# A change to a kernel

A Trainium2 kernel in raw Bass. Each change is traced through the code before it is run; then its result is given, and at the end why.

## The inputs

From the reference program:

~~~python
kernel_name = 'mk_adj_ffn_d2_adj_r2_b4b8c9'
~~~

The reference program's inputs, by name, type and shape:

~~~text
x: float32 [4096, 256]
adj: float32 [4096, 4096]
L0_gnn_W: float32 [256, 256]
L0_gnn_b: float32 [256]
L0_ffn_Wg: float32 [256, 8]
L0_ffn_bg: float32 [8]
L0_ffn_W1: float32 [8, 256, 1024]
L0_ffn_b1: float32 [8, 1024]
L0_ffn_W2: float32 [8, 1024, 256]
L0_ffn_b2: float32 [8, 256]
L1_gnn_W: float32 [256, 256]
L1_gnn_b: float32 [256]
~~~

## The kernel

This version passes the check below. Parts that the changes do not touch are left out, as marked.

~~~python
import concourse.bass as bass
from concourse import mybir
P = 128
T = 4096
NT = T // P
D = 256
DC = D // P
F = 1024
FC = F // P
E = 8
G = 8
NG = NT // G
SWEEP = 1024
NS = T // SWEEP
OT = SWEEP // P
# ... lines 16 to 21 left out
SLOT = 256
SR = SLOT // P
OWN = E // SR
MAX_SLOTS = OWN + (2 * T + E * (SLOT - P - 1)) // SLOT
MAX_PAIRS = (MAX_SLOTS + 1) // 2
BLOCKS = 2 * MAX_PAIRS * SR
WS = 64.0
# ... lines 29 to 31 left out
F16 = mybir.dt.float16
# ... lines 33 to 36 left out
AX = mybir.AxisListType.X
ds = bass.ds
UNITS = 2 * E * DC
W2_UNIT0 = E * DC
# ... lines 41 to 43 left out
LAST_SLOT = 2 * MAX_PAIRS
# ... lines 45 to 48 left out
SUM_SCALE = 0.25
SUM2_SCALE = 1.0 / 512
W0C = D + 2 + E
class Steps:
    def __init__(self, eng, sem, base=0):
        self.eng, self.sem, self.base, self.n = eng, sem, base, 0
    def did(self, ins):
        ins.then_inc(self.sem, 1)
        self.n += 1
    def wait(self):
        self.eng.wait_ge(self.sem, self.base + self.n)
    def link(self, ins):
        self.did(ins)
        self.wait()
def program(nc, x, adjT, W0, b0, Wg, bg, W1, b1t, W2, b2, WL, bL, identity, upper, out):
    ln_rows = nc.dram_tensor("ln_rows", [T + P, ROW], F32, kind="Internal").ap()
    x_rows = nc.dram_tensor("x_rows", [T + P, D], F32, kind="Internal").ap()
    end = nc.sbuf_usable_end - 32
    bottom = -(-nc.sbuf_base // 64) * 64
    X_AT = (end - NT * D * 4) // 64 * 64
    W_AT = X_AT + NT * D * 4 - UNITS * 2 * 1024 * 2
    size = {F32: 4, F16: 2, I32: 4, I16: 2}
    class Region:
        def __init__(self, at, top):
            self.at, self.top = at, top
        def __call__(self, name, shape, dt):
            n = size[dt]
            for k in shape[1:]:
                n *= k
            t = nc.alloc_sbuf_tensor_at(name, shape, dt, offset=self.at)
            self.at += -(-n // 64) * 64
            assert self.at <= self.top, (name, self.at, self.top)
            return t
    keep = Region(bottom, W_AT)
    ident = keep("ident", [P, P], F32)
    ident16 = keep("ident16", [P, P], F16)
    before = keep("before", [P, P], F32)
    ones = keep("ones", [P, P], F32)
    before16 = keep("before16", [P, P], F16)
    ones16 = keep("ones16", [P, P], F16)
    zeros16 = keep("zeros16", [P, P], F16)
# ... lines 90 to 93 left out
    xg = keep("xg", [P, NT, E], F32)
# ... lines 95 to 132 left out
    root_warm = keep("root_warm", [P, 1], F32)
# ... lines 134 to 140 left out
    agg = work("agg", [P, NT, D], F32)
# ... lines 142 to 151 left out
    pb = [nc.alloc_psum_tensor(f"bank{i}", [P, 512], F32) for i in range(8)]
    sems = {}
    def sem(name):
        if name not in sems:
            sems[name] = nc.alloc_semaphore(name)
        return sems[name]
    def tile_stats(v, st, b, row):
        st.wait()
        st.did(v.memset(carry[:, 0:1], 0.0))
        st.did(v.bn_stats(stats[:, b, :], row))
    def norm_root(a, tag, turn):
        a.wait_ge(sem(tag + "var_ready"), turn + 1)
        a.activation(std[:, :], mv[:, :, 1], ACT.Sqrt, bias=eps_col[:, 0:1]).then_inc(sem(tag + "std_ready"), 1)
    def project(pe, dst, hi, lo, cols, w, width):
        k = 0
        for c in range(DC):
            for left, right in ((hi, 0), (lo, 0), (hi, 1)):
                last = pe.matmul(dst, left[:, c, cols], w[:, right, c, 0:width], start=(k == 0), stop=(k == 3 * DC - 1))
# ... lines 170 to 172 left out
        for _ in range(n):
# ... lines 174 to 177 left out
    feat0 = w("feat0", [P, NT, 2, D], F16)
# ... lines 179 to 182 left out
    rows_late = w("rows_late", [P, NT // 2, 2 * D], F16)
    w = Region(AFTER_AGG, W_AT)
    spent = w("spent", [P, SWEEP], F16)
    SUM_AT = w.at
    sum_hi = w("sum_hi", [P, DC, SWEEP], F16)
    sum_lo = w("sum_lo", [P, DC, SWEEP], F16)
    xn_ring = Region(SUM_AT, w.at)("xn_ring", [P, XN_RING, D], F32)
    SUMS_END = w.at
    stats0 = w("stats0", [P, NT, 6], F32)
    mv0 = w("mv0", [P, NT, 2], F32)
# ... lines 193 to 208 stand in the diff
    xn8 = w("xn8", [P, G, D], F32)
    w = Region(SUM_AT, SUMS_END)
    row_hot = [w(f"row_hot{i}", [P, HOTS, P], F16) for i in range(2)]
    blk_hot = [w(f"blk_hot{i}", [P, HOTS, BLOCKS], F16) for i in range(2)]
    chosen16 = [w(f"chosen16{k}", [P, NT, E], F16) for k in range(2)]
# ... lines 214 to 224 left out
    row = w("row", [P, 2, NT], F32)
# ... lines 226 to 241 left out
    w1_v = w1_flat.rearrange("p (h a t) f -> p a t h f", h=2, t=2)
    weights = [(ident[:, :], identity),
# ... lines 244 to 251 stand in the diff
              (b1_sb[:, :], b1t)]
    x_v = x.rearrange("(n p) d -> p n d", p=P)
# ... lines 254 to 256 left out
    other = lambda s: pb[4 * ((s + 1) % 2):4 * ((s + 1) % 2) + 4]
    late = other(NS - 1) + mine(NS - 1)
# ... lines 259 to 265 stand in the diff
    def unit_out(u, h):
        return w1_v[:, u, h, :, :]
    def unit_in(t):
        return unit_f[t][:, :].rearrange("p (h f) -> p h f", h=2)
    def middle_stage(u):
        return stage[(u - W2_UNIT0) % MIDDLE_RING]
# ... lines 272 to 275 left out
    def over_tiles(ap):
        return ap.unsqueeze(1).broadcast_to([P, NT, E])
    def over_experts(ap):
        return ap.unsqueeze(2).broadcast_to([P, NT, E])
    AHEAD = 4
    w = Region(WORK_AT, LATE_AT)
    rows = w("rows", [P, SR, ROW], F32)
    rows_end = w.at
    warm_row = Region(WORK_AT + 8192, LATE_AT)("warm_row", [P, D], F32)
    first_tokens = keep("first_tokens", [P, AHEAD * SR], I32)
    def gather(pool, indices, at):
        for r in range(SR):
# ... lines 288 to 309 stand in the diff
                    for dst, src in consts:
                        sp.dma_start(dst, src).then_inc(sem("consts_loaded"), 16)
            def store_x1(g):
                sp.wait_ge(sem("x1_ready"), (g + 1) * G)
                sp.dma_start(x_rows[g * G * P:(g + 1) * G * P, :].rearrange("(n p) d -> p n d", p=P), agg[:, g * G:(g + 1) * G, :]
                             ).then_inc(sem("x1_stored"), 16)
            def store_rows(g):
                sp.wait_ge(sem("rows_lo_ready"), (g + 1) * G)
# ... lines 318 to 320 left out
            def load_middle_unit(u):
                k = u - W2_UNIT0
                if k >= MIDDLE_RING:
                    sp.wait_ge(sem("middle_lo"), k - MIDDLE_RING + 1)
                sp.dma_start(middle_stage(u)[:, :].rearrange("p (f d) -> p f d", d=D), W2_u[k]
                             ).then_inc(sem(f"middle_loaded{k % MIDDLE_RING}"), 16)
            for k in range(4):
                sp.wait_ge(sem("adj_used"), 3 * NT + 29 + k + RING)
                sp.wait_ge(sem("deg_ready"), 3 * NT + 29 + k + RING)
# ... lines 330 to 342 left out
            for k in range(2):
                sp.wait_ge(sem(f"early_stored{k}"), 16 * (NT // 8))
            for k in range(UNITS - LATE_UNIT0):
                sp.dma_start(late_stage[k][:, :].rearrange("p (f d) -> p f d", d=D), W2_u[LATE_UNIT0 - W2_UNIT0 + k]
                             ).then_inc(sem("late_loaded"), 16)
            for u in range(W2_UNIT0 + 10, LATE_UNIT0):
                load_middle_unit(u)
            sp.wait_ge(sem("mix_ready"), 1)
            sp.dma_start(ln_rows[0:T, D:ROW].rearrange("(n p) d -> p n d", p=P), mix[:, :, :]
                         ).then_inc(sem("mix_stored"), 16)
            sp.wait_ge(sem("x1_stored"), 16 * NG)
            sp.wait_ge(sem("late_stored"), 16 * 2)
# ... lines 355 to 364 stand in the diff
            pool.iota(val_i[:, 0:NT // 2], [[P, NT // 2]], base=-T // 2, channel_multiplier=1).then_inc(sem("numbers_set"), 1)
            pool.iota(val_i[:, NT // 2:NT], [[P, NT // 2]], base=1, channel_multiplier=1).then_inc(sem("numbers_set"), 1)
# ... lines 367 to 369 left out
            pool.iota(slots_i[:, :], [[SLOT, 2 * MAX_PAIRS]], base=0, channel_multiplier=0).then_inc(sem("numbers_set"), 1)
            def split_row(n):
# ... lines 372 to 388 stand in the diff
                    pool.wait_ge(sem("x1_ready"), 2 * m + 2 - G)
                k = 2 * m % G
                pool.dma_start(x_ring[:, k:k + 2, :], x_v[:, 2 * m:2 * m + 2, :]).then_inc(sem(f"x_again{m % (G // 2)}"), 16)
            def low_row(n):
                pool.wait_ge(sem("rows_hi_ready"), n + 1)
                pool.tensor_tensor(place(n)[:, D:2 * D], xn8[:, n % G, :], place(n)[:, 0:D], ALU.subtract
                                   ).then_inc(sem("rows_lo_ready"), 1)
            def store_pair(n):
                pool.wait_ge(sem("rows_lo_ready"), n + 2)
# ... lines 398 to 406 stand in the diff
                low_row(n)
# ... lines 408 to 410 left out
            def split_middle(u):
                pool.wait_ge(sem("middle_hi"), 2 * (u - W2_UNIT0) + 2)
                pool.tensor_tensor(experts[:, u, 1, :], middle_stage(u)[:, :], experts[:, u, 0, :], ALU.subtract
# ... lines 414 to 434 left out
            gather(pool, first_tokens, 0)
# ... lines 436 to 442 stand in the diff
            def row_factors(g):
                at, tiles = PIECES[g]
                part = slice(at, at + tiles)
                v.wait_ge(sem(f"x_loaded{g}"), 16)
                st.wait()
                st.did(v.memset(carry[:, 0:1], 0.0))
                for n in range(at, at + tiles):
                    st.did(v.bn_stats(stats0[:, n, :], agg[:, n, :]))
                st.wait()
                for n in range(at, at + tiles):
                    st.did(v.bn_aggr(mv0[:, n, :], stats0[:, n, :]))
                st.wait()
                v.tensor_scalar(var[:, part], mv0[:, part, 1], EPS, None, ALU.add).then_inc(sem("n0_var_ready"), 1)
                v.wait_ge(sem("n0_std_ready"), g + 1)
                st.link(v.reciprocal(r[:, part], root[:, part]))
                st.link(v.tensor_tensor(t1[:, part], r[:, part], r[:, part], ALU.mult))
                st.link(v.tensor_tensor(t2[:, part], t1[:, part], var[:, part], ALU.mult))
                st.link(v.tensor_scalar(t1[:, part], t2[:, part], -0.5, 1.5, ALU.mult, ALU.add))
                st.link(v.tensor_tensor(t2[:, part], t1[:, part], r[:, part], ALU.mult))
                st.link(v.tensor_copy(r[:, part], t2[:, part]))
            def rows(g):
                at, tiles = PIECES[g]
                for n in range(at, at + tiles):
                    if n >= XN_RING:
# ... lines 467 to 476 stand in the diff
                    v.wait_ge(sem("sum_hi_ready"), s * 4 + k + 1)
                    v.scalar_tensor_tensor(out=sum_lo[:, c, ib * HALF_SWEEP:(ib + 1) * HALF_SWEEP], in0=mine(s)[k][:, :],
                                           scalar=SUM_SCALE, in1=sum_hi[:, c, ib * HALF_SWEEP:(ib + 1) * HALF_SWEEP],
                                           op0=ALU.mult, op1=ALU.subtract).then_inc(sem("sum_lo_ready"), 1)
            def take_rows(n):
                bank = other(n // OT + 1)[n % OT % 4]
                v.wait_ge(sem("agg_ps_ready"), n + 1)
                v.tensor_copy(tail[:, n, :], bank[:, D:W0C])
                v.tensor_copy(agg[:, n, :], bank[:, 0:D]).then_inc(sem("agg_taken"), 1)
            def centre_weights():
                v.wait_ge(sem("weights_loaded"), 16 * len(weights))
# ... lines 488 to 500 stand in the diff
            def split_w0():
                for k, ws in enumerate((w0s, wLs)):
                    v.wait_ge(sem("w_hi_ready"), k + 1)
                    v.scalar_tensor_tensor(out=ws[:, 1, :, 0:D], in0=w_f[:, k, :, :], scalar=WS, in1=ws[:, 0, :, 0:D],
                                           op0=ALU.mult, op1=ALU.subtract).then_inc(sem("w_lo_ready"), 1)
            def take_w0T():
                v.wait_ge(sem("w0T_ps_ready"), 1)
                v.tensor_copy(w0T[:, :, :].rearrange("p c n -> p (c n)"), pb[7][:, :]).then_inc(sem("w0T_ready"), 1)
            def split_w0g():
                v.wait_ge(sem("w0g_ps_ready"), 1)
                w0g = pb[7][:, 0:DC * E].rearrange("p (c e) -> p c e", c=DC)
                v.tensor_scalar(w0s[:, 0, :, D + 2:W0C], w0g, WS, None, ALU.mult).then_inc(sem("w0g_ready"), 1)
# ... lines 513 to 532 stand in the diff
                for dst, src in ((val, val_i), (count16, count_i), (spare, spare_i), (before16, before)):
                    v.tensor_copy(dst[:, :], src[:, :]).then_inc(sem("numbers_taken"), 1)
                for e in range(E):
                    v.memset(rev[:, e:e + 1], float(E - e)).then_inc(sem("numbers_taken"), 1)
                    v.memset(own_at[:, e:e + 1], float(P * e)).then_inc(sem("numbers_taken"), 1)
# ... lines 538 to 566 stand in the diff
                v.wait_ge(sem("deg_ready"), RING + 3 * NT + at + tiles)
                st.link(v.tensor_reduce(dg[:, part], degp[:, :, part].rearrange("p s j -> p j s"), AX, ALU.add))
                st.link(v.tensor_scalar(dg[:, part], dg[:, part], WS * FLAG * SUM_SCALE, None, ALU.mult))
# ... lines 570 to 585 left out
            def row_stats(n):
                st.wait()
# ... lines 588 to 590 left out
            def row_roots(g, meanwhile=None):
                part = slice(g * G, (g + 1) * G)
                st.wait()
                st.did(v.memset(carry[:, 1:2], 0.0))
                for b in range(G):
                    st.did(v.bn_aggr(mv[:, b, :], stats[:, b, :]))
                st.wait()
                v.tensor_scalar(ve[:, :], mv[:, :, 1], EPS, None, ALU.add).then_inc(sem("n1_var_ready"), 1)
                if meanwhile is not None:
                    meanwhile()
                v.wait_ge(sem("n1_std_ready"), g + 1)
                st.link(v.reciprocal(rstd[:, :], std[:, :]))
                st.link(v.tensor_tensor(nt1[:, :], rstd[:, :], rstd[:, :], ALU.mult))
                st.link(v.tensor_tensor(nt2[:, :], nt1[:, :], ve[:, :], ALU.mult))
                st.link(v.tensor_scalar(nt1[:, :], nt2[:, :], -0.5, 1.5, ALU.mult, ALU.add))
                st.link(v.tensor_tensor(r1[:, part], nt1[:, :], rstd[:, :], ALU.mult))
                if g:
                    v.scalar_tensor_tensor(out=shift1[:, part], in0=mv[:, :, 0], scalar=-1.0, in1=r1[:, part],
                                           op0=ALU.mult, op1=ALU.mult).then_inc(sem("shift_ready"), 1)
            def normalise(n):
# ... lines 611 to 616 stand in the diff
            for n in range(G):
                row_stats(n)
            row_roots(0)
# ... lines 620 to 643 left out
            st = Steps(v, sem("v_route"))
            v.wait_ge(sem("numbers_taken"), 4 + 2 * E)
            v.wait_ge(sem("xg_taken"), 1)
# ... lines 647 to 651 left out
            def pick(scores, best, one_hot):
# ... lines 653 to 656 left out
                st.wait()
                v.tensor_tensor(one_hot, key, over_experts(nearest[:, :]), ALU.is_equal).then_inc(sem("choice_ready"), 1)
# ... lines 659 to 663 left out
            st.wait()
            v.tensor_tensor(gap[:, :], gap_top, best[0][:, :], ALU.subtract).then_inc(sem("gap_ready"), 1)
# ... lines 666 to 670 left out
            st.wait()
# ... lines 672 to 690 left out
            st.wait()
            for k in range(2):
                st.did(v.tensor_single_scalar(blk_i[k], place_i[k], P.bit_length() - 1, ALU.arith_shift_right))
            st.wait()
# ... lines 695 to 697 left out
            st.wait()
            for k in range(2):
                st.did(v.tensor_copy(row[:, k, :], place_i[k]))
            st.wait()
# ... lines 702 to 706 left out
            for q in range(BATCHES):
# ... lines 708 to 714 left out
                if q == BATCHES // 2:
# ... lines 716 to 721 left out
                    st.wait()
# ... lines 723 to 731 left out
            st.wait()
            v.sem_inc(sem("tokens_ready"), 1)
            st.link(v.tensor_copy(slots_f, slots_i[:, :]))
            st.link(v.tensor_tensor(past, slots_f.unsqueeze(2).broadcast_to([P, 2 * MAX_PAIRS, E]),
                                    end_at[:, :].unsqueeze(1).broadcast_to([P, 2 * MAX_PAIRS, E]), ALU.is_ge))
            st.link(v.tensor_reduce(slots_f, past, AX, ALU.add))
            st.did(v.tensor_scalar(table[:, 0:2 * MAX_PAIRS], slots_f, float(E - 1), None, ALU.min))
            st.link(v.tensor_scalar(table[:, LAST_SLOT:LAST_SLOT + 1], end_at[:, E - 1:E], -1.0, None, ALU.add))
            st.link(v.tensor_single_scalar(table[:, LAST_SLOT:LAST_SLOT + 1], table[:, LAST_SLOT:LAST_SLOT + 1],
# ... lines 741 to 749 stand in the diff
                a.wait_ge(sem("n0_var_ready"), g + 1)
                a.activation(norm0[4][:, part], norm0[0][:, part], ACT.Sqrt).then_inc(sem("n0_std_ready"), 1)
            def high_row(n):
                a.wait_ge(sem("xn_ready"), n + 1)
                a.copy(feat0[:, n, 0, 0:LAST], xn_ring[:, n % XN_RING, 0:LAST]).then_inc(sem("hid_hi_ready"), 1)
            def add_degree(s, j):
                a.wait_ge(sem(f"adj_full{j % RING}"), (s * (NT // RING) + j // RING) * 16 + 16)
                a.wait_ge(sem("deg_ready"), s * NT + j + RING)
                a.activation(spent[:, :], adj_f[j % RING][:, :], ACT.Copy, accum_out=degp[:, s, j:j + 1]
                             ).then_inc(sem("deg_ready"), 1)
                if (s, j) in UNIT_AT:
                    u = UNIT_AT[s, j]
                    a.wait_ge(sem(f"unit_loaded{u % 2}"), u // 2 * 16 + 16)
                    a.mul(unit_out(u, 0), unit_in(u % 2), WS).then_inc(sem("unit_hi"), 1)
            def high_sums(s):
                a.wait_ge(sem("adj_used"), (s + 1) * NT + RING)
                if s:
                    a.wait_ge(sem("agg_ps_ready"), s * OT)
                for k in range(4):
                    ib, c = k // DC, k % DC
                    a.activation(sum_hi[:, c, ib * HALF_SWEEP:(ib + 1) * HALF_SWEEP], mine(s)[k][:, :], ACT.Copy,
                                 scale=SUM_SCALE).then_inc(sem("sum_hi_ready"), 1)
            def late_root(g):
                a.wait_ge(sem("n1_var_ready"), g + 1)
                a.activation(std[:, :], ve[:, :], ACT.Sqrt).then_inc(sem("n1_std_ready"), 1)
# ... lines 775 to 786 left out
            def take_tail(n):
                a.wait_ge(sem("x1_ready"), n + 1)
# ... lines 789 to 797 stand in the diff
                next_high_rows(min(NT, 4 + j * 4 // 3), min(NT, 4 + (j + 1) * 4 // 3))
                add_degree(0, j)
                if j == 23:
                    a.wait_ge(sem("b0_loaded"), 16)
                    for k, ws in enumerate((w0s, wLs)):
                        a.mul(ws[:, 0, :, 0:D], w_f[:, k, :, :], WS).then_inc(sem("w_hi_ready"), 1)
# ... lines 804 to 818 left out
            def high_middle(u):
# ... lines 820 to 823 left out
                a.mul(experts[:, u, 0, :], middle_stage(u)[:, :], WS).then_inc(sem("middle_hi"), 1)
                a.mul(middle_stage(u)[:, :], middle_stage(u)[:, :], WS).then_inc(sem("middle_hi"), 1)
# ... lines 826 to 848 left out
            a.wait_ge(sem("middle_lo"), LATE_UNIT0 - W2_UNIT0)
            a.wait_ge(sem("late_loaded"), 16 * (UNITS - LATE_UNIT0))
            for k in range(UNITS - LATE_UNIT0):
                a.mul(experts[:, LATE_UNIT0 + k, 0, :], late_stage[k][:, :], WS).then_inc(sem("late_hi"), 1)
        @block.tensor
        def _(pe):
            pe.sem_inc(sem("adj_used"), RING)
            def tile_sums(s, j):
                pe.wait_ge(sem(f"adj_full{j % RING}"), (s * (NT // RING) + j // RING) * 16 + 16)
                if s == 0:
                    pe.wait_ge(sem("hid_lo_ready"), j + 1 + 2)
                for h in range(2):
                    for c in range(DC):
                        for ib in range(IB):
                            last = pe.matmul(mine(s)[ib * DC + c][:, :], feat0[:, j, h, c * P:(c + 1) * P],
                                             adj_0[j % RING][:, ib * HALF_SWEEP:(ib + 1) * HALF_SWEEP],
                                             start=(j == 0 and h == 0), stop=(j == NT - 1 and h == 1))
                last.then_inc(sem("adj_used"), 1)
# ... lines 867 to 891 stand in the diff
                    for c in range(DC):
                        last = pe.matmul(pb[7][:, 0:E], ones[:, :], wg_sb[:, c, :], start=(c == 0), stop=(c == DC - 1))
                    last.then_inc(sem("wg_sum_ready"), 1)
                if j == 21:
                    pe.wait_ge(sem("b0_loaded"), 16)
                    pe.wait_ge(sem("wgc_ready"), 1)
                    for kc in range(DC):
# ... lines 899 to 932 stand in the diff
                        n = (s - 1) * OT + j - at
                        if j == at:
                            pe.wait_ge(sem("w_lo_ready"), 2)
                            pe.wait_ge(sem("pick_set"), 1)
                            pe.wait_ge(sem("sum_lo_ready"), s * 4)
                        if s < NS - 1:
                            pe.wait_ge(sem("agg_taken"), n + 1)
                        elif n >= 2 * OT + 4:
                            pe.wait_ge(sem("x1_ready"), n - 4 + 1)
                        rows_out(n, other(s)[n % OT % 4])
            pe.wait_ge(sem("x1_ready"), (NS - 1) * OT)
            keep_busy(pe, late[0], 16)
            for k in range(OT):
                pe.wait_ge(sem("sum_lo_ready"), (NS - 1) * 4 + k // 4 * DC + DC)
# ... lines 947 to 949 left out
            pe.wait_ge(sem("tail_taken"), OT)
# ... lines 951 to 955 left out
            pe.matmul(pb[1][:, 0:NT * E], ones16[:, :], chosen[1], start=False, stop=True).then_inc(sem("ranks_ready"), 1)
# ... lines 957 to 964 left out
    w.at = rows_end
# ... lines 966 to 977 left out
    with nc.Block(no_gpsimd_drain=True) as block:
        @block.sync
        def _(sp):
            sp.dma_start(b2_all[:, :, :].rearrange("p e n -> p (e n)"), b2.rearrange("(a e) n -> a (e n)", a=1).partition_broadcast(P)
                         ).then_inc(sem("b2_loaded"), 16)
            sp.wait_ge(sem("w2_parts"), UNITS - W2_UNIT0)
            for j in range(EARLY):
                sp.dma_start(adj_early[j][:, :], adj_v[j, :, 0:SWEEP]).then_inc(sem(f"adj_g_full{j}"), 16)
        @block.gpsimd
        def _(pool):
            pool.sem_inc(sem("y_free"), SR)
# ... lines 989 to 1005 left out
            last = pool.value_load(table[0:1, LAST_SLOT:LAST_SLOT + 1], min_val=2 * T // SLOT - 1, max_val=MAX_SLOTS - 1)
# ... lines 1007 to 1030 left out
        def _(pe):
            last_slot = pe.value_load(table[0:1, LAST_SLOT:LAST_SLOT + 1], min_val=2 * T // SLOT - 1, max_val=MAX_SLOTS - 1)
            def transposes(s):
                pe.wait_ge(sem("rows_loaded"), (s + 1) * (16 * SR))
                dst = pb[0][:, :].bitcast(F16).rearrange("p (h c n) -> p h c n", h=2, c=DC)
                for h in range(2):
                    for c in range(DC):
                        for r in range(SR):
                            last = pe.transpose(dst[:, h, c, r * P:(r + 1) * P],
# ... lines 1040 to 1045 left out
            def first_layer(s, e, q):
                pe.wait_ge(sem("act_f_ready"), s * FQ + q + 1)
                for k in range(2):
                    f = 2 * q + k
                    for mine_e, at, width in shares_of(e):
                        m = 0
                        for c in range(DC):
                            for wh, xh in ((0, 0), (0, 1), (1, 0)):
                                last = pe.matmul(pb[2 + q][:, k * SLOT + at:k * SLOT + at + width],
# ... lines 1055 to 1058 left out
            def second_layer(s, e, q):
                pe.wait_ge(sem("act_h_ready"), s * FQ + q + 1 + FQ)
                for k in range(2):
                    f = 2 * q + k
                    for ah, wh in ((0, 0), (0, 1), (1, 0)):
                        for r in range(SR):
                            last = pe.matmul(pb[6 + r][:, 0:D], act_h[:, ah, f, r * P:(r + 1) * P],
# ... lines 1066 to 1104 left out
        def _(a):
# ... lines 1106 to 1110 left out
            def gelus(s, e):
                for q in range(FQ):
                    a.wait_ge(sem("act_ps_ready"), s * FQ + q + 1)
                    a.wait_ge(sem("act_h_ready"), s * FQ + q + 1)
                    for k in range(2):
                        for mine_e, at, width in shares_of(e):
                            last = a.activation(act_f[q][:, k, at:at + width], pb[2 + q][:, k * SLOT + at:k * SLOT + at + width], ACT.Gelu,
# ... lines 1118 to 1125 left out
        def _(v):
# ... lines 1127 to 1141 left out
            def next_rows(s):
                e = experts_of(s)
                v.wait_ge(sem("rT_ps_ready"), s + 1)
                if e[0] is e[1]:
                    last = v.tensor_copy(gates[:, ds(s * SR, SR)], rows[:, :, ds(D + e[0], 1)].rearrange("p r a -> p (r a)"))
                else:
                    for r in range(SR):
                        last = v.tensor_copy(gates[:, s * SR + r:s * SR + r + 1], rows[:, r, D + e[r]:D + e[r] + 1])
# ... lines 1150 to 1156 left out
            def take_y(s):
# ... lines 1158 to 1160 left out
                for r in range(SR):
                    last = v.scalar_tensor_tensor(out=y_f[:, r, :], in0=pb[6 + r][:, 0:D], scalar=1.0 / WS,
# ... lines 1163 to 1227 left out
    scale = w("scale", [P, G], F32)
# ... lines 1229 to 1232 left out
    shift = w("shift", [P, G], F32)
# ... lines 1234 to 1255 left out
    assert sum(tiles for _, tiles in GROUPS) == NT
# ... lines 1257 to 1270 left out
    with nc.Block(no_gpsimd_drain=True) as block:
        @block.sync
        def _(sp):
# ... lines 1274 to 1298 left out
        def _(pool):
# ... lines 1300 to 1325 left out
        def _(v):
            v.sem_inc(sem("proj_ready"), 4)
            v.sem_inc(sem("x3_ready"), 2)
            def factors(st, tiles, tag, turn):
# ... lines 1330 to 1332 left out
                for b in range(tiles):
                    last = v.bn_aggr(mv[:, b, :], stats[:, b, :])
# ... lines 1335 to 1346 left out
            def low_sums(s):
                for k in range(halves(s) * DC):
                    ib, c = k // DC, k % DC
                    v.wait_ge(sem("agg_hi_ready"), sums_before(s) + k + 1)
                    v.scalar_tensor_tensor(out=agg_lo[:, c, ib * HALF_SWEEP:(ib + 1) * HALF_SWEEP], in0=mine(s)[k][:, :],
                                           scalar=SUM2_SCALE, in1=agg_hi[:, c, ib * HALF_SWEEP:(ib + 1) * HALF_SWEEP],
                                           op0=ALU.mult, op1=ALU.subtract).then_inc(sem("agg_lo_ready"), 1)
# ... lines 1354 to 1436 left out
        def _(a):
            def high_sums(s):
# ... lines 1439 to 1441 left out
                for k in range(halves(s) * DC):
                    ib, c = k // DC, k % DC
                    a.activation(agg_hi[:, c, ib * HALF_SWEEP:(ib + 1) * HALF_SWEEP], mine(s)[k][:, :], ACT.Copy,
                                 scale=SUM2_SCALE).then_inc(sem("agg_hi_ready"), 1)
# ... lines 1446 to 1463 left out
        def _(pe):
# ... lines 1465 to 1467 left out
            def tile_sums(s, j):
# ... lines 1469 to 1474 left out
                for h in range(2):
                    for c in range(DC):
                        for ib in range(halves(s)):
                            last = pe.matmul(mine(s)[ib * DC + c][:, :], feat[:, j, h, c * P:(c + 1) * P],
# ... lines 1479 to 1522 left out
~~~

## The check

Each version is built for the chip and then run in the instruction-level simulator with its race detector on. The run must end, and the outputs must be finite and agree with the reference within bounds. A version can fail by a data race, a semaphore race, a deadlock, NaN or inf, wrong values, a read of memory that it has not written, or a refusal by the build. The simulator fills memory that was never written with NaN and refuses most reads of bytes that still belong to an earlier tile. The race detector takes semaphore waits and drains, with what follows from them, as order. Queue order serves between TensorE's matmuls and transposes, except in the row-tile case below; on another engine it does not order a compute instruction's write after an earlier compute instruction's read, whatever the distance. It also counts as data races, when nothing orders them, two engines on one PSUM bank and 32-partition quadrant, reads included; two matmuls from different row tiles of one tiling mode into one bank and quadrant; and two Pool instructions in which different Q7 cores both read or both write the same 16 partitions, the cores being counted from each operand's start partition. A wait on an engine's compute instruction covers its earlier compute instructions. Most reads of SBUF or PSUM bytes last written under another tensor's name are refused, padding included.

## Change 1, to the kernel above

~~~diff
--- before.py
+++ after.py
@@ -193,16 +193,21 @@
     norm0 = [w(f"norm0{i}", [P, NT], F32) for i in range(5)]
     SHARED_AT = w.at
     unit_f = [w(f"unit_f{i}", [P, 1024], F32) for i in range(2)]
+    TURNED_AT = w.at
     w_f = w("w_f", [P, 2, DC, D], F32)
     w0_end = w("w0_end", [P, D], F32)
     wg_sb = w("wg_sb", [P, DC, E], F32)
-    wg_end = w("wg_end", [P, E], F32)
-    wgx = w("wgx", [P, DC, E], F32)
-    wgx16 = w("wgx16", [P, DC, 2, E], F16)
     wgc = w("wgc", [P, DC, E], F32)
     w0T = w("w0T", [P, DC, D], F32)
-    xT = [w(f"xT{i}", [P, 2, DC, P], F16) for i in range(2)]
+    w = Region(TURNED_AT, W_AT)
+    wg_turned = w("wg_turned", [P, E, D], F32)
+    TURN_AT = w.at
+    wg_rows = w("wg_rows", [P, D // 2, E], F32)
+    wg_total = w("wg_total", [P, E], F32)
+    w = Region(TURN_AT, W_AT)
     zrow = w("zrow", [P, ROW], F32)
+    PRODUCTS = 4
+    products = Region(TURN_AT, TURN_AT + D // 2 * E * 4)("products", [P, PRODUCTS, D], F32)
     w = Region(SHARED_AT, W_AT)
     x_ring = w("x_ring", [P, G, D], F32)
     rows_early = w("rows_early", [P, 4, 2 * D], F16)
@@ -244,8 +249,7 @@
                (w_f[:, 0, :, :], W0.rearrange("(c p) n -> p c n", p=P)),
                (w_f[:, 1, :, :], WL.rearrange("(c p) n -> p c n", p=P)),
                (w0_end[:, :], W0[D - 1:D, :].partition_broadcast(P)),
-               (wg_sb[:, :, :], Wg.rearrange("(c p) n -> p c n", p=P)),
-               (wg_end[:, :], Wg[D - 1:D, :].partition_broadcast(P))]
+               (wg_sb[:, :, :], Wg.rearrange("(c p) n -> p c n", p=P))]
     consts = [(before[:, :], upper),
               (bL_all[:, :], bL.rearrange("(a n) -> a n", a=1).partition_broadcast(P)),
               (bg_all[:, :], bg.rearrange("(a n) -> a n", a=1).partition_broadcast(P)),
@@ -259,7 +263,7 @@
     LAST = D - 1
     BIG = 3.0e38
     UNIT_AT = {}
-    for s, at in ((0, range(5, 30, 8)), (1, range(4, 30, 5)), (2, range(4, 30, 5))):
+    for s, at in ((0, range(12, 30, 12)), (1, range(4, 30, 4)), (2, range(4, 30, 4))):
         for j in at:
             UNIT_AT[s, j] = len(UNIT_AT)
     assert len(UNIT_AT) == W2_UNIT0 and NS == 4 and RING == G
@@ -288,22 +292,45 @@
             pool.indirect_dma_start(rows[:, r, :], None, ln_rows[:, :],
                                     bass.IndirectOffsetOnAxis(ap=indices[:, at + r:at + r + 1], axis=0)
                                     ).then_inc(sem("rows_loaded"), 16)
-    XT_FROM, XT_EACH, ROWS_OUT_AT, ROWS_OUT_LAST = 20, 3, 4, 20
-    PIECES = ((0, 2), (2, 6), (8, 8), (16, 8), (24, 8))
+    ROWS_OUT_AT = 20
+    PIECES = ((0, 4), (4, 4), (8, 8), (16, 8), (24, 8))
+    X_AFTER = {0: 1, 2: 2, 5: 3, 7: 4}
+    ROOT_BEFORE = {0: 0, 4: 1, 8: 2, 13: 3, 21: 4}
     with nc.Block(no_gpsimd_drain=True) as block:
         @block.sync
         def _(sp):
             def load_unit(u):
                 sp.wait_ge(sem("unit_lo"), u + 1)
                 sp.dma_start(unit_f[u % 2][:, :], W1_unit[u]).then_inc(sem(f"unit_loaded{u % 2}"), 16)
+            def load_x(g):
+                at, tiles = PIECES[g]
+                sp.dma_start(agg[:, at:at + tiles, :], x_v[:, at:at + tiles, :]).then_inc(sem(f"x_loaded{g}"), 16)
+            def load_gate_rows(h):
+                sp.dma_start(wg_rows[:, :, :].rearrange("p d e -> p (d e)"),
+                             Wg[h * (D // 2):(h + 1) * (D // 2), :].rearrange("(a d) e -> a (d e)", a=1).partition_broadcast(P)
+                             ).then_inc(sem("wg_rows_loaded"), 16)
+            load_x(0)
             for s in range(NS):
                 for j in range(NT):
                     sp.wait_ge(sem("adj_used"), s * NT + j + 1)
                     sp.wait_ge(sem("deg_ready"), s * NT + j + 1)
                     sp.dma_start(adj_f[j % RING][:, :], adj_v[j, :, s * SWEEP:(s + 1) * SWEEP]).then_inc(sem(f"adj_full{j % RING}"), 16)
-                    if (s, j) == (0, 3):
+                    if s == 0 and j in X_AFTER:
+                        load_x(X_AFTER[j])
+                    if (s, j) == (0, 6):
                         for dst, src in weights:
                             sp.dma_start(dst, src).then_inc(sem("weights_loaded"), 16)
+                    if (s, j) == (0, 22):
+                        sp.wait_ge(sem("w0_centred"), 1)
+                        sp.dma_start(w_f[LAST % P:LAST % P + 1, 0, DC - 1, :], b0.rearrange("(a n) -> a n", a=1)).then_inc(sem("b0_loaded"), 16)
+                    if (s, j) == (1, 4):
+                        sp.wait_ge(sem("w_lo_ready"), 2)
+                        sp.wait_ge(sem("w0g_ready"), 2)
+                        sp.wait_ge(sem("spare_zeroed"), 32)
+                        load_gate_rows(0)
+                    if (s, j) == (1, 6):
+                        sp.wait_ge(sem("wg_half_turned"), 1)
+                        load_gate_rows(1)
                     if (s, j) in UNIT_AT:
                         load_unit(UNIT_AT[s, j])
                 if s == 0:
@@ -355,10 +382,10 @@
             sp.wait_ge(sem("mix_stored"), 16)
         @block.gpsimd
         def _(pool):
+            pool.memset(ones16[:, :], 1.0).then_inc(sem("ones_set"), 1)
+            pool.memset(zeros16[:, :], 0.0).then_inc(sem("ones_set"), 1)
             pool.memset(feat0[:, :, 0, LAST:D], 1.0).then_inc(sem("ones_set"), 1)
             pool.memset(feat0[:, :, 1, LAST:D], 0.0).then_inc(sem("ones_set"), 1)
-            pool.memset(ones16[:, :], 1.0).then_inc(sem("ones_set"), 1)
-            pool.memset(zeros16[:, :], 0.0).then_inc(sem("ones_set"), 1)
             pool.memset(w0s[:, :, :, D:D + 2], 0.0).then_inc(sem("ones_set"), 1)
             pool.memset(zrow[:, :], 0.0).then_inc(sem("zrow_set"), 1)
             pool.memset(ones[:, :], 1.0).then_inc(sem("ones_set"), 1)
@@ -372,17 +399,23 @@
                 pool.wait_ge(sem("hid_hi_ready"), n + 1)
                 pool.tensor_tensor(feat0[:, n, 1, 0:LAST], xn_ring[:, n % XN_RING, 0:LAST], feat0[:, n, 0, 0:LAST], ALU.subtract
                                    ).then_inc(sem("hid_lo_ready"), 1)
+            pool.sem_inc(sem("unit_lo"), 2)
             pool.sem_inc(sem("hid_lo_ready"), 2)
             for n in range(NT):
                 split_row(n)
             pool.wait_ge(sem("weights_loaded"), 16 * len(weights))
             pool.wait_ge(sem("ones_set"), 6)
             pool.tensor_copy(w0s[:, 0, DC - 1, D:D + 1], ident[:, LAST % P:LAST % P + 1]).then_inc(sem("pick_set"), 1)
-            pool.wait_ge(sem("w0_centred"), 1)
-            pool.dma_start(w_f[LAST % P:LAST % P + 1, 0, DC - 1, :], b0.rearrange("(a n) -> a n", a=1)).then_inc(sem("b0_loaded"), 16)
             pool.wait_ge(sem("zrow_set"), 1)
             pool.dma_start(ln_rows[T:, :], zrow[:, :]).then_inc(sem("spare_zeroed"), 16)
             pool.dma_start(x_rows[T:, :], zrow[:, 0:D]).then_inc(sem("spare_zeroed"), 16)
+            def split_unit(u):
+                pool.wait_ge(sem("unit_hi"), u + 1)
+                pool.tensor_scalar(unit_f[u % 2][:, :], unit_f[u % 2][:, :], WS, None, ALU.mult).then_inc(sem("unit_scaled"), 1)
+                pool.wait_ge(sem("unit_scaled"), u + 1)
+                pool.tensor_tensor(unit_out(u, 1), unit_in(u % 2), unit_out(u, 0), ALU.subtract).then_inc(sem("unit_lo"), 1)
+            for u in range(W2_UNIT0):
+                split_unit(u)
             pool.wait_ge(sem("spare_zeroed"), 32)
             def load_x_again(m):
                 if m >= G // 2:
@@ -398,9 +431,6 @@
                 pool.dma_start(ln_rows[n * P:(n + 2) * P, 0:D].rearrange("(n p) d -> p n d", p=P), rows_early[:, n % 4:n % 4 + 2, :].bitcast(F32)
                                ).then_inc(sem(f"early_stored{n // 2 % 2}"), 16)
             pool.wait_ge(sem("unit_lo"), W2_UNIT0 + 2)
-            pool.wait_ge(sem("xT_used"), NT)
-            pool.wait_ge(sem("w_lo_ready"), 2)
-            pool.wait_ge(sem("w0g_ready"), 2)
             for m in range(G):
                 load_x_again(m)
             for n in range(2 * G):
@@ -436,7 +466,6 @@
             pool.wait_ge(sem("warmed"), 16)
         @block.vector
         def _(v):
-            v.sem_inc(sem("unit_lo"), 2)
             v.sem_inc(sem("agg_taken"), 4)
             st = Steps(v, sem("v_norm0"))
             var, r, t1, t2, root = norm0
@@ -467,10 +496,6 @@
                         v.wait_ge(sem("hid_lo_ready"), n + 1 + 2 - XN_RING)
                     v.tensor_scalar(xn_ring[:, n % XN_RING, :], agg[:, n, :], mv0[:, n, 0:1], r[:, n:n + 1], ALU.subtract, ALU.mult
                                     ).then_inc(sem("xn_ready"), 1)
-            def split_unit(u):
-                v.wait_ge(sem("unit_hi"), u + 1)
-                v.scalar_tensor_tensor(out=unit_out(u, 1), in0=unit_in(u % 2), scalar=WS, in1=unit_out(u, 0),
-                                       op0=ALU.mult, op1=ALU.subtract).then_inc(sem("unit_lo"), 1)
             def low_sums(s):
                 for k in range(4):
                     ib, c = k // DC, k % DC
@@ -488,13 +513,6 @@
                 v.tensor_tensor(w_f[:, 0, :, :], w_f[:, 0, :, :], w0_end[:, :].unsqueeze(1).broadcast_to([P, DC, D]), ALU.subtract
                                 ).then_inc(sem("w0_centred"), 1)
                 v.tensor_copy(ident16[:, :], ident[:, :]).then_inc(sem("ident16_ready"), 1)
-                v.tensor_tensor(wgx[:, :, :], wg_sb[:, :, :], wg_end[:, :].unsqueeze(1).broadcast_to([P, DC, E]), ALU.subtract
-                                ).then_inc(sem("wgx_ready"), 1)
-                v.wait_ge(sem("wgx_ready"), 1)
-                v.tensor_scalar(wgx16[:, :, 0, :], wgx[:, :, :], WS, None, ALU.mult).then_inc(sem("wgx_ready"), 1)
-                v.wait_ge(sem("wgx_ready"), 2)
-                v.scalar_tensor_tensor(out=wgx16[:, :, 1, :], in0=wgx[:, :, :], scalar=WS, in1=wgx16[:, :, 0, :],
-                                       op0=ALU.mult, op1=ALU.subtract).then_inc(sem("wgx_ready"), 1)
                 v.wait_ge(sem("wg_sum_ready"), 1)
                 v.scalar_tensor_tensor(out=wgc[:, :, :], in0=pb[7][:, 0:E].unsqueeze(1).broadcast_to([P, DC, E]), scalar=-1.0 / D,
                                        in1=wg_sb[:, :, :], op0=ALU.mult, op1=ALU.add).then_inc(sem("wgc_ready"), 1)
@@ -513,20 +531,29 @@
                 v.wait_ge(sem("w0g_ready"), 1)
                 v.scalar_tensor_tensor(out=w0s[:, 1, :, D + 2:W0C], in0=w0g, scalar=WS, in1=w0s[:, 0, :, D + 2:W0C],
                                        op0=ALU.mult, op1=ALU.subtract).then_inc(sem("w0g_ready"), 1)
-            def take_transposed(n):
-                v.wait_ge(sem("xT_ps_ready"), n + 1)
-                if n >= 2:
-                    v.wait_ge(sem("xT_used"), n - 1)
-                v.tensor_copy(xT[n % 2][:, :, :, :].rearrange("p h c n -> p (h c n)"), pb[4 + n % 2][:, 0:D].bitcast(F16)
-                              ).then_inc(sem("xT_ready"), 1)
-            def take_x_gates():
-                st = Steps(v, sem("v_xg"))
-                v.wait_ge(sem("xT_used"), NT)
-                sums = pb[6][:, :].rearrange("p (n h e) -> p n h e", n=NT, h=2)
-                st.link(v.tensor_copy(xg[:, :, :], sums[:, :, 0, :]))
-                st.link(v.tensor_tensor(xg[:, :, :], sums[:, :, 1, :], xg[:, :, :], ALU.add))
-                st.link(v.scalar_tensor_tensor(out=t1[:, :], in0=var[:, :], scalar=1.0 / WS, in1=r[:, :], op0=ALU.mult, op1=ALU.mult))
-                v.tensor_tensor(xg[:, :, :], xg[:, :, :], over_experts(t1[:, :]), ALU.mult).then_inc(sem("xg_taken"), 1)
+            gate_steps = Steps(v, sem("v_gates"))
+            def turn_gate_rows(h):
+                v.wait_ge(sem("wg_rows_loaded"), 16 * (h + 1))
+                v.tensor_copy(wg_turned[:, :, h * (D // 2):(h + 1) * (D // 2)], wg_rows[:, :, :].rearrange("p d e -> p e d")
+                              ).then_inc(sem("wg_half_turned"), 1)
+            def total_gate_rows():
+                v.wait_ge(sem("wg_half_turned"), 2)
+                v.tensor_reduce(wg_total[:, :], wg_turned[:, :, :], AX, ALU.add).then_inc(sem("wg_totalled"), 1)
+            def x_gates(first, end):
+                for half in range(first, end):
+                    n = half // 2
+                    for e in range(half % 2 * (E // 2), half % 2 * (E // 2) + E // 2):
+                        k = gate_steps.n
+                        if k >= PRODUCTS:
+                            v.wait_ge(sem("v_gates"), k - PRODUCTS + 1)
+                        gate_steps.did(v.tensor_tensor_reduce(out=products[:, k % PRODUCTS, :], in0=agg[:, n, :], in1=wg_turned[:, e, :], scale=1.0,
+                                                              scalar=0.0, op0=ALU.mult, op1=ALU.add, accum_out=xg[:, n, e:e + 1]))
+            def centre_x_gates():
+                v.wait_ge(sem("wg_totalled"), 1)
+                shift = products[:, 0, :].rearrange("p (n e) -> p n e", e=E)
+                gate_steps.wait()
+                gate_steps.link(v.tensor_tensor(shift, over_experts(mv0[:, :, 0]), over_tiles(wg_total[:, :]), ALU.mult))
+                v.tensor_tensor(xg[:, :, :], xg[:, :, :], shift, ALU.subtract).then_inc(sem("xg_taken"), 1)
             def take_numbers():
                 v.wait_ge(sem("numbers_set"), 6)
                 v.wait_ge(sem("consts_loaded"), 16 * len(consts))
@@ -538,29 +565,31 @@
             for g in range(len(PIECES)):
                 row_factors(g)
                 rows(g)
-            centre_weights()
-            split_unit(0)
-            split_unit(1)
-            for n in range(NT):
-                take_transposed(n)
-                if n == 10:
-                    take_w0T()
-                    split_w0()
-                if n == 18:
-                    split_unit(2)
+                if g == 3:
+                    centre_weights()
+            take_w0T()
+            split_w0()
             split_w0g()
-            take_x_gates()
-            split_unit(3)
-            take_numbers()
+            for h in range(2):
+                turn_gate_rows(h)
+            total_gate_rows()
+            BEFORE, BESIDE, BEHIND = 16, OT, 5
+            done = 0
             for s in (1, 2):
-                low_sums(s - 1)
-                u = UNIT_AT[s, 4]
-                split_unit(u)
+                if s == 1:
+                    x_gates(0, 2)
+                    low_sums(0)
+                    take_numbers()
+                    x_gates(2, BEFORE)
+                else:
+                    low_sums(s - 1)
+                    x_gates(done, done + BEFORE)
+                done += BEFORE
                 for k in range(OT):
                     take_rows((s - 1) * OT + k)
-                    if k % 2:
-                        split_unit(u + 1 + k // 2)
-                split_unit(u + 5)
+                    x_gates(done + k, done + k + 1)
+                x_gates(done + BESIDE, done + BESIDE + BEHIND)
+                done += BESIDE + BEHIND
             st = Steps(v, sem("v_norm1"))
             def degrees(at, tiles):
                 part = slice(at, at + tiles)
@@ -611,6 +640,8 @@
                 v.tensor_scalar(xn8[:, n % G, :], agg[:, n, :], mv[:, n % G, 0:1], r1[:, n:n + 1], ALU.subtract, ALU.mult
                                 ).then_inc(sem("xn8_ready"), 1)
             low_sums(2)
+            x_gates(done, 2 * NT)
+            centre_x_gates()
             degrees(0, G)
             for n in range(G):
                 add_mean(n)
@@ -741,9 +772,9 @@
                                            SLOT.bit_length() - 1, ALU.arith_shift_right))
         @block.scalar
         def _(a):
-            for g, (at, tiles) in enumerate(PIECES):
-                a.dma_start(agg[:, at:at + tiles, :], x_v[:, at:at + tiles, :]).then_inc(sem(f"x_loaded{g}"), 16)
             a.sem_inc(sem("deg_ready"), RING)
+            a.wait_ge(sem("ones_set"), 1)
+            a.activation(root_warm[:, :], ones16[:, 0:1], ACT.Sqrt)
             def row_roots(g):
                 at, tiles = PIECES[g]
                 part = slice(at, at + tiles)
@@ -789,9 +820,8 @@
                 a.copy(tail[:, n, :], late[n - 3 * G][:, D:W0C]).then_inc(sem("tail_taken"), 1)
             def next_high_rows(n, until):
                 for n in range(n, until):
-                    starts = [at for at, tiles in PIECES]
-                    if n in starts:
-                        row_roots(starts.index(n))
+                    if n in ROOT_BEFORE:
+                        row_roots(ROOT_BEFORE[n])
                     high_row(n)
             next_high_rows(0, 4)
             for j in range(NT):
@@ -867,25 +897,6 @@
             def rows_out(n, bank):
                 k = n % OT
                 project(pe, bank[:, 0:W0C], sum_hi, sum_lo, slice(k * P, (k + 1) * P), w0s, W0C).then_inc(sem("agg_ps_ready"), 1)
-            def transpose_row(n):
-                pe.wait_ge(sem("hid_lo_ready"), n + 1 + 2)
-                if n >= 2:
-                    pe.wait_ge(sem("xT_ready"), n - 1)
-                dst = pb[4 + n % 2][:, 0:D].bitcast(F16).rearrange("p (h c n) -> p h c n", h=2, c=DC)
-                for h in range(2):
-                    for c in range(DC):
-                        last = pe.transpose(dst[:, h, c, :], feat0[:, n, h, c * P:(c + 1) * P], ident16[:, :])
-                last.then_inc(sem("xT_ps_ready"), 1)
-            def gate_row(n):
-                pe.wait_ge(sem("xT_ready"), n + 1)
-                k = 0
-                for c in range(DC):
-                    for h, width in ((0, 2 * E), (1, E)):
-                        last = pe.matmul(pb[6][:, n * 2 * E:n * 2 * E + width], xT[n % 2][:, h, c, :],
-                                         wgx16[:, c, :, :].rearrange("p h e -> p (h e)")[:, 0:width],
-                                         start=(k == 0), stop=(k == 3))
-                        k += 1
-                last.then_inc(sem("xT_used"), 1)
             def weight_work(j):
                 if j == 10:
                     pe.wait_ge(sem("weights_loaded"), 16 * len(weights))
@@ -899,34 +910,27 @@
                         for c in range(DC):
                             last = pe.transpose(pb[7][:, kc * D + c * P:kc * D + (c + 1) * P], w_f[:, 0, c, kc * P:(kc + 1) * P], ident[:, :])
                     last.then_inc(sem("w0T_ps_ready"), 1)
-                if j == 30:
+                if j == 26:
                     pe.wait_ge(sem("w0T_ready"), 1)
                     for c in range(DC):
                         for kc in range(DC):
                             last = pe.matmul(pb[7][:, c * E:(c + 1) * E], w0T[:, kc, c * P:(c + 1) * P], wgc[:, kc, :],
                                              start=(kc == 0), stop=(kc == DC - 1))
                     last.then_inc(sem("w0g_ps_ready"), 1)
+            pe.wait_ge(sem("ones_set"), 2)
+            for _ in range(70):
+                pe.matmul(pb[7][:, 0:P], ones16[:, :], zeros16[:, :], start=True, stop=True)
             pe.wait_ge(sem("ones_set"), 6)
             pe.wait_ge(sem("hid_hi_ready"), 1)
             for j in range(NT):
                 tile_sums(0, j)
                 weight_work(j)
-                if j == XT_FROM:
-                    pe.wait_ge(sem("ident16_ready"), 1)
-                    pe.wait_ge(sem("wgx_ready"), 3)
-                if j >= XT_FROM:
-                    for n in range((j - XT_FROM) * XT_EACH, min(NT, (j - XT_FROM + 1) * XT_EACH)):
-                        transpose_row(n)
-                        if n:
-                            gate_row(n - 1)
-            gate_row(NT - 1)
             for s in range(1, NS):
                 if s == 1:
-                    pe.wait_ge(sem("xg_taken"), 1)
                     pe.wait_ge(sem("w0g_ready"), 2)
                 else:
                     pe.wait_ge(sem("agg_taken"), (s - 1) * OT + 4)
-                at = ROWS_OUT_LAST if s == NS - 1 else ROWS_OUT_AT
+                at = ROWS_OUT_AT
                 for j in range(NT):
                     tile_sums(s, j)
                     if at <= j < at + OT:
~~~

### Trace

1. Diff in order.
   - Layout: TURNED_AT is placed after unit_f. wg_turned overlays w_f, w0_end, wg_sb, wgc and w0T. wg_rows, zrow and products share TURN_AT. wgx, wgx16, wg_end and xT are gone.
   - The weights list loses one entry. UNIT_AT, PIECES, X_AFTER, ROOT_BEFORE and ROWS_OUT_AT are new values.
   - sync: x loads, the b0 load and two wg_rows loads.
   - Pool: memset order, split_unit moved here, three waits removed before load_x_again.
   - Vector: the transposes and take_x_gates go; turn_gate_rows, total_gate_rows, x_gates and centre_x_gates come.
   - Scalar: a Sqrt warm-up and root order. TensorE: 70 warm matmuls in pb[7], pb[4] to pb[6] gate work removed, w0g at j=26.

2. Bytes from SHARED_AT. unit_f is 0..8192. w_f, w0_end, wg_sb, wgc and w0T take 4096+1024+64+64+2048 = 7296, ending at 15488. wg_turned is 8192..16384, wg_rows and products are 16384..20480, wg_total ends at 20544. products needs 4·256·4 = 4096 and its top is TURN_AT+4096, so it fits exactly. x_ring is 0..8192, rows_early 8192..12288, xn8 12288..20480. The peak rises by 64 bytes over xn8's. The allocations below are partly left out, so the total against W_AT cannot be formed.

3. Units. range(12,30,12) gives 2, range(4,30,4) gives 7 twice: 16 = W2_UNIT0. `load_unit(u)` waits unit_lo >= u+1; Pool adds 2 first, then one per unit, so unit u-2 is finished. The in-place scaling waits unit_hi, and the subtraction waits `unit_scaled` >= u+1. The operands start at partition 0, so each Q7 core stays on its own partitions. Unit 2 at (1,4) needs split_unit(0), which needs the mul at (0,12) and Pool's 32 split rows; neither waits for (1,4). No cycle.

4. Memset order: ones16, zeros16, two feat0, w0s, ones make 6. TensorE's >=2 and ScalarE's >=1 name the first ones, all from one engine. The warm matmuls write pb[7], which nobody reads before the j=10 sum restarts it.

5. Can the first phase lock? XN_RING is at most 8, because the ring fits the 8192 bytes of the sums.
   - row_roots(3) precedes high_row(13) and needs rows(2) to n=15, hence split_row(7) with a ring of 8, or 11 with 4; high rows to 12 are out.
   - row_roots(4) precedes high_row(21), at j=13. It needs rows(3), split_row(15) or 19, and centre_weights, which waits wg_sum_ready from TensorE j=10. Degrees 0..12 give deg_ready 21, so adj tiles to 20 may load, and TensorE reaches 10.
   - The x loads at j = 0, 2, 5, 7 and the weights at j=6 need only the initial ring credit of 8.

6. b0: sync at (0,22) needs 15 used tiles, then w0_centred. TensorE waits b0_loaded at j=21, after 21 earlier tiles, so the load is reachable. The w0g step at j=26 waits w0T_ready; vector reaches take_w0T after rows(4), which needs split_row(23), available from ScalarE j=14. Closed.

7. Gate rows. Sync at (1,4) waits w_lo_ready 2, w0g_ready 2 and spare_zeroed 32, so both zrow DMAs have landed before wg_rows is written. Is wg_turned's overwrite of w_f, wgc and w0T ordered? Vector's wait on wg_rows_loaded follows that DMA. w0g_ready 2 follows w0g_ps_ready, so TensorE's reads of w0T and wgc are over; w_lo_ready 2 covers the reads of w_f by ScalarE and vector. The second load waits wg_half_turned 1. total_gate_rows waits 2, which also ends the last read of wg_rows before products is written. Sync (1,6) needs tile 30 of sweep 0, which needs nothing from vector's turning.

8. x_gates reads raw x from agg, and take_rows overwrites it. Is every tile read first?
   - s=1: halves 0..15 are tiles 0..7; take_rows(0..7) follow, with halves 16..23 between and 24..28 after; done = 29.
   - s=2: halves 29..44 reach tile 22; take_rows(8..15) follow. done becomes 58.
   - Halves 58..63 finish tiles 29 to 31 after low_sums(2), before the tiles of the last sweep are touched.

9. Same-engine order of that overwrite. Queue order is not enough, so a wait is needed. Gate k waits v_gates >= k-3. After half 15, k=63 has waited for 60, covering tile 0's gates 0..7. Tile 7's last gate is 63; before take_rows(7), half 22 has run gates to 91 and waited 88. For s=2, tile 15's gates end at 127, and half 44 ends at 179. Each products slot is rewritten only after gate k-4. Closed.

10. Arithmetic: the old value was (x-mean)·Wg through xn times var·r. The new one is x·Wg minus mean·sum(Wg), the same. shift holds 32·8 = 256 elements in slot 0, written after `gate_steps.wait()` at 256. The links order its read, and v_route waits xg_taken. mv0 is now read late; no printed overlay writes it, although some region lines are left out.

11. Later overlays. xn8's write follows `st.link` waits in row_roots, which cover earlier vector reads of products and wg_turned. rows_early is written behind xn8_ready. x_ring covers only unit_f, and Pool waits unit_lo 18. The three removed waits guarded bytes that x_ring does not touch.

12. PSUM. Sweep 1 writes pb[4] to pb[7] behind w0g_ready 2, which ends vector's reads of pb[7]; pb[6] has no gate reader now. With rows out at 20, n runs over j = 20..27 < 32. agg_taken >= n+1 and the sweep start wait of (s-1)·8+4 are met by takes that vector makes without later TensorE work. ScalarE high_sums waits agg_ps_ready s·8. take_numbers needs the consts, issued after sweep 0. No cycle.

13. Weighing: no fault follows from the printed lines. The riskiest access is take_rows over agg after the x_gates reads, closed by `v.wait_ge(sem("v_gates"), k - PRODUCTS + 1)`. What remains is 64 bytes of space, unseen overlays of mv0 and the builder's view of `tensor_tensor_reduce`. A pass is expected.

Verdict before the run: it passes the check (chance of passing: 82 in 100).

### Result

The version passed the check. It also gave the right result on a Trainium2 chip.

## Why change 1 passed

A near version failed with a data race:

~~~text
RaceCondition: Single-core race (core 0)
WRITE(products_148) without proper synchronization with prior op WRITE(products_148) which is DVE instruction #148, but this WRITE is only synchronized with DVE instructions through #146.
Prior Instruction I-1207 : DVE TENSOR_TENSOR_REDUCE out=[dt.float32@products_148_set:[[256, 128], [1, 256]], dt.float32@xg_60_set:[[256, 128], [1, 1]]] in=[dt.float32@agg_103_set:[[8192, 128], [1, 256]], dt.float32@wg_turned_144_set:[[2048, 128], [1, 256]], 0, 1] isa_opcode=174 verify=True op_name=TENSOR_TENSOR_REDUCE rd1_en=True subdim=0 shape=CustomDveShape.TTSS imm2=0.0 row=1 perf_max=0 stateful=False 
[cut]
~~~

From that version to this one:

~~~diff
--- before.py
+++ after.py
@@ -207,6 +207,6 @@
     w = Region(TURN_AT, W_AT)
     zrow = w("zrow", [P, ROW], F32)
-    products = w("products", [P, D], F32)
-    assert w.at <= TURN_AT + D // 2 * E * 4
+    PRODUCTS = 4
+    products = Region(TURN_AT, TURN_AT + D // 2 * E * 4)("products", [P, PRODUCTS, D], F32)
     w = Region(SHARED_AT, W_AT)
     x_ring = w("x_ring", [P, G, D], F32)
@@ -539,13 +539,17 @@
             def total_gate_rows():
                 v.wait_ge(sem("wg_half_turned"), 2)
-                gate_steps.did(v.tensor_reduce(wg_total[:, :], wg_turned[:, :, :], AX, ALU.add))
+                v.tensor_reduce(wg_total[:, :], wg_turned[:, :, :], AX, ALU.add).then_inc(sem("wg_totalled"), 1)
             def x_gates(first, end):
                 for half in range(first, end):
                     n = half // 2
                     for e in range(half % 2 * (E // 2), half % 2 * (E // 2) + E // 2):
-                        gate_steps.did(v.tensor_tensor_reduce(out=products[:, :], in0=agg[:, n, :], in1=wg_turned[:, e, :], scale=1.0,
+                        k = gate_steps.n
+                        if k >= PRODUCTS:
+                            v.wait_ge(sem("v_gates"), k - PRODUCTS + 1)
+                        gate_steps.did(v.tensor_tensor_reduce(out=products[:, k % PRODUCTS, :], in0=agg[:, n, :], in1=wg_turned[:, e, :], scale=1.0,
                                                               scalar=0.0, op0=ALU.mult, op1=ALU.add, accum_out=xg[:, n, e:e + 1]))
             def centre_x_gates():
-                shift = products[:, :].rearrange("p (n e) -> p n e", e=E)
+                v.wait_ge(sem("wg_totalled"), 1)
+                shift = products[:, 0, :].rearrange("p (n e) -> p n e", e=E)
                 gate_steps.wait()
                 gate_steps.link(v.tensor_tensor(shift, over_experts(mv0[:, :, 0]), over_tiles(wg_total[:, :]), ALU.mult))
~~~

The easiest place to break is `x_gates`: 256 `tensor_tensor_reduce` instructions on one engine write a small scratch that nobody needs. The near version had one `products` row and no wait between gates, so consecutive gates wrote the same bytes. Its message says a WRITE of `products_148` was not synchronized with the prior WRITE, DVE instruction #148, but only with DVE instructions through #146. The prior op is a gate; the later one is cut off, likely the next gate.

The rule comes from the check and the message: queue order on VectorE does not order two writes. The Trainium skill's Vector engine page agrees for reads after writes, saying the DRAIN is not a data-visibility fence.

Here `v.wait_ge(sem("v_gates"), k - PRODUCTS + 1)` runs before gate k writes `products[:, k % PRODUCTS, :]`. Gate 4 waits for 1, so gate 0 is done with slot 0; gate 255 waits for 252, covering gate 251. `total_gate_rows` moved to `wg_totalled`, so `v_gates` counts gates alone until `centre_x_gates` links one more step after the last gate. The same waits order `take_rows` after the reads of `agg`: before tile 0 is overwritten, gate 63 has waited for 60, past gate 7. The near version's effect on a chip was not run.

The trace in hindsight. The forecast was right. Step 9 decided it: it showed that a slot is rewritten only after gate k-4, and that the `agg` reads end before `take_rows`. Its numbers recount: 60, 91 and 88, 127 and 179.

Step 6 undercounts in "after 21 earlier tiles": `tile_sums(0, j)` runs before `weight_work(j)`, so the wait at j=21 follows 22 tiles, 0 to 21. Its conclusion stands, since 15 suffice. Its "split_row(23)" holds for a ring of 8 only; XN_RING is left out.

Steps 2 and 10 rested on left-out allocations, and step 12 on the left-out `mine`. The pass settles the doubts of step 13: the space, the overlays of `mv0`, and the builder's acceptance of `tensor_tensor_reduce`.

To carry over. When a VectorE loop writes a full-size output only as scratch, check that each rewrite of a slot waits on the completion of the slot's previous writer, and that no other instruction's increment can bring the semaphore to that count before the writer completes.
